# A change to a kernel

A Trainium2 kernel in raw Bass. Each change is traced through the code before it is run; then its result is given, and at the end why.

## The inputs

From the reference program:

~~~python
kernel_name = 'mk_seq_postln_d1_jaxref_r8_59e7ca'
~~~

The reference program's inputs, by name, type and shape:

~~~text
L0_attn_x: float32 [32, 256, 128]
L0_attn_W_in: float32 [512, 128]
L0_attn_conv_w: float32 [256, 1, 4]
L0_attn_conv_b: float32 [256]
L0_attn_W_x: float32 [33, 256]
L0_attn_A_log: float32 [256, 16]
L0_attn_D_param: float32 [256]
L0_attn_W_dt: float32 [256, 1]
L0_attn_b_dt: float32 [256]
L0_attn_W_out: float32 [128, 256]
L0_ffn_w1_w: float32 [512, 128]
L0_ffn_w1_s: float32 [512]
L0_ffn_w2_w: float32 [512, 128]
L0_ffn_w2_s: float32 [512]
L0_ffn_h1_w: float32 [512, 512]
L0_ffn_h1_s: float32 [512]
L0_ffn_h2_w: float32 [512, 512]
L0_ffn_h2_s: float32 [512]
L0_ffn_w3_w: float32 [128, 512]
L0_ffn_w3_s: float32 [128]
~~~

## The kernel

This version passes the check below. Parts that the changes do not touch are left out, as marked.

~~~python
from contextlib import ExitStack
import numpy as np
import concourse.bass as bass
from concourse import mybir
F32 = mybir.dt.float32
ALU = mybir.AluOpType
ACT = mybir.ActivationFunctionType
P = 128
SEQS, SEQ, DM = 32, 256, 128
DI, NS, TAPS = 256, 16, 4
NC = DI // P
HID = 512
NH = HID // P
TB = 512
NT = TB // P
PER = TB // SEQ
NB = SEQS * SEQ // TB
SN, SD = 8, 16
NG = NS // SN
GT = 4
GROUPS = NG * DI // SD // GT
TILES = GROUPS * GT
STEPS = TILES // 2
HALF = STEPS // NC
PARITIES = 2
LOADS = NC * PARITIES
SLOTS = 3
DA_RING = 8
H_PAIRS = 4
P_PAIRS = 4
AHEAD = 6
EPS = 1e-5
CW, CB, DP, WD, BD = 0, 4, 5, 6, 7
CHP = 8
def states_of(k):
    return (0, 0, 1, 1, 1, 1, 0, 0)[k]
def build(nc, xT, xtok, win, wx, chp, alog, cwrow, sel, wout, w1, w2, h1, h2, w3, scales, w3s, ident_in, out):
    with ExitStack() as ctx:
        def sb(name, shape, dt=F32):
            return ctx.enter_context(nc.sbuf_tensor(name, shape, dt))
        def ps(name, shape):
            return ctx.enter_context(nc.psum_tensor(name, shape, F32))
        def sem(name):
            return ctx.enter_context(nc.semaphore(name))
        win_sb = sb("win_sb", [P, 2 * DI])
        wc1 = sb("wc1", [P, TAPS, P])
# ... lines 47 to 53 left out
        chp_sb = sb("chp_sb", [P, NC, CHP])
# ... lines 55 to 59 left out
        mhalf, eps = sb("mhalf", [P, NT]), sb("eps", [P, NT])
        xT_sb = sb("xT_sb", [P, TB])
        xtok_sb = sb("xtok_sb", [P, NT, DM])
        conv = sb("conv", [P, TB])
        xs = sb("xs", [P, 2, NC, TB])
        zs = sb("zs", [P, 2, NC, TB])
        rows = sb("rows", [P, P])
        soft = sb("soft", [P, NC, TB])
        dts = sb("dts", [P, NC, TB])
        xds = sb("xds", [P, NC, TB])
        brep = sb("brep", [P, 2, NG, TB])
        crep = sb("crep", [P, 2, NG, TB])
        dtr = sb("dtr", [P, SLOTS, GT, TB])
        xdr = sb("xdr", [P, SLOTS, GT, TB])
# ... lines 74 to 85 left out
        yo = r2
# ... lines 87 to 90 left out
        scr_rows = nc.dram_tensor("scr_rows", [2, 2 * NS, TB], F32, kind="Internal").ap()
        scr_dt = nc.dram_tensor("scr_dt", [2, NC, PARITIES, SD, GT, TB], F32, kind="Internal").ap()
        scr_xd = nc.dram_tensor("scr_xd", [2, NC, PARITIES, SD, GT, TB], F32, kind="Internal").ap()
        U = [ps(f"U{i}", [P, TB]) for i in range(2)]
        X = ps("X", [P, TB])
        Y = [ps(f"Y{c}", [P, TB]) for c in range(NC)]
        G = [ps(f"G{i}", [P, TB]) for i in range(3)]
# ... lines 98 to 102 left out
        s_dt0, s_xd0 = sem("s_dt0"), sem("s_xd0")
        s_xT, s_xtok = sem("s_xT"), sem("s_xtok")
        s_ip, s_conv0, s_tap, s_c1, s_xs = sem("s_ip"), sem("s_conv0"), sem("s_tap"), sem("s_c1"), sem("s_xs")
        s_z, s_zc, s_zs = sem("s_z"), sem("s_zc"), sem("s_zs")
        s_pr, s_rows, s_store = sem("s_pr"), sem("s_rows"), sem("s_store")
        s_b = [[sem(f"s_b{par}{g}") for g in range(NG)] for par in range(2)]
        s_c = [[sem(f"s_c{par}{g}") for g in range(NG)] for par in range(2)]
        s_dtb, s_pre, s_soft, s_dt, s_xd = sem("s_dtb"), sem("s_pre"), sem("s_soft"), sem("s_dt"), sem("s_xd")
        s_dts = [sem(f"s_dts{c}") for c in range(NC)]
        s_xds = [sem(f"s_xds{c}") for c in range(NC)]
        s_dtr = [sem(f"s_dtr{i}") for i in range(SLOTS)]
        s_xdr = [sem(f"s_xdr{i}") for i in range(SLOTS)]
        s_X, s_start = sem("s_X"), sem("s_start")
        s_dA, s_u, s_h, s_p, s_y = sem("s_dA"), sem("s_u"), sem("s_h"), sem("s_p"), sem("s_y")
        s_gate, s_op = sem("s_gate"), sem("s_op")
# ... lines 118 to 123 left out
        s_r2, s_l2, s_rs2, s_yo, s_out = sem("s_r2"), sem("s_l2"), sem("s_rs2"), sem("s_yo"), sem("s_out")
        def halves(x):
            return x.rearrange("p (s t) -> p s t", s=PER)
        def flat(x):
            return x.rearrange("p a b -> p (a b)")
        def tile_of(x, t):
            return x[:, t * P:(t + 1) * P]
        G0, G1, G2, Y0, Y1 = G[0][:], G[1][:], G[2][:], Y[0][:], Y[1][:]
        BROWS0, BDT0 = U[1][:], G2
        BROWS, BDT = G1, G2
        BZ, BC1 = G2, G1
        BOUT, BX1, BW3 = Y1, Y1, G0
        BGATE = (G2, G1, Y1, G2)
        BUP = (Y1, G2, G1, G0)
        BH1 = (G0, G1, G2, G0)
        BH2 = (G1, G2, G0, G1)
        BLAST = (U[0][:], U[1][:], X[:], Y0)
        def bank_in(b):
            return G0 if b < 2 else Y0
        def rows_of(b, t):
            return scr_rows[b % 2, :, t * P:(t + 1) * P]
        def load_of(k):
            c, i = divmod(k, GROUPS // NC)
            return c, i % PARITIES, i < PARITIES
        def group_no(b, c, e):
            return LOADS * b + PARITIES * c + e
        def slot_of(b, k):
            c, e, _ = load_of(k)
            return group_no(b, c, e) % SLOTS
        def rounds(run):
            for j in range(NB + 2):
                run(j, j < NB, j + 2 < NB, j + 1 < NB, 1 <= j <= NB, j >= 2)
        block = ctx.enter_context(nc.Block())
        @block.sync
        def _(sp):
            def load_xT(b):
                sp.dma_start(xT_sb[:], xT[:, bass.ts(b, TB)]).then_inc(s_xT, 16)
            def store_rows(b, ts):
                for t in ts:
                    sp.dma_start(rows_of(b, t), rows[t * 2 * NS:(t + 1) * 2 * NS, :]).then_inc(s_store, 16)
            def spread_rows(b):
                for g in (0, 1):
                    for o, s_o, at in ((brep, s_b, 0), (crep, s_c, NS)):
                        piece = scr_rows[b % 2, at + g * SN:at + (g + 1) * SN, :]
                        sp.dma_start(o[:, b % 2, g, :], piece.unsqueeze(1).to_broadcast([SN, SD, TB])).then_inc(s_o[b % 2][g], 16)
            def store_steps(b, c, scr, x, s_stored):
                to = scr[b % 2, c].rearrange("e d q t -> q (e d) t")
                sp.dma_start(to, x[:, c, :]).then_inc(s_stored[c], 16)
            def spread_steps(b, c, e, scr, o, s_o):
                slot = group_no(b, c, e) % SLOTS
                piece = scr[b % 2, c, e].rearrange("d q t -> d (q t)")
                sp.dma_start(flat(o[:, slot, :, :]), piece.unsqueeze(0).to_broadcast([SN, SD, GT * TB])).then_inc(s_o[slot], 16)
            load_xT(0)
            sp.dma_start(wc1[:], cwrow.to_broadcast([P, TAPS * P])).then_inc(s_cw, 16)
            sp.dma_start(wx_sb[:], wx.rearrange("(c p) m -> p c m", p=P)).then_inc(s_wx, 16)
            sp.dma_start(ident[:], ident_in).then_inc(s_ident, 16)
            sp.dma_start(sel_sb[:], sel).then_inc(s_sel, 16)
            sp.dma_start(sc_sb[:], scales).then_inc(s_weights, 16)
            sp.dma_start(wout_sb[:], wout.rearrange("(c p) m -> p c m", p=P)).then_inc(s_weights, 16)
            sp.wait_ge(s_rows, 1)
            store_rows(0, range(0, NT, 2))
            sp.wait_ge(s_store, 16 * NT)
            spread_rows(0)
            for c in range(NC):
                for scr, x, s_x, s_stored in ((scr_dt, dts, s_dt, s_dts), (scr_xd, xds, s_xd, s_xds)):
                    sp.wait_ge(s_x, 1 + c)
                    store_steps(0, c, scr, x, s_stored)
                for e in range(PARITIES if c == 0 else 1):
                    sp.wait_ge(s_dts[c], 16)
                    spread_steps(0, c, e, scr_dt, dtr, s_dtr)
                    sp.wait_ge(s_xds[c], 16)
                    spread_steps(0, c, e, scr_xd, xdr, s_xdr)
                if c == 0:
                    sp.wait_ge(s_z, 2)
                    load_xT(1)
            sp.dma_start(w1_sb[:], w1).then_inc(s_weights, 16)
            sp.dma_start(w2_sb[:], w2).then_inc(s_weights, 16)
            sp.dma_start(h1_sb[:], h1.rearrange("(c p) m -> p c m", p=P)).then_inc(s_weights, 16)
# ... lines 202 to 204 left out
            def run(j, scan, intake, front, back, tail):
                I, A, F, T = j + 2, j + 1, j - 1, j - 2
                if scan and j > 0:
                    sp.wait_ge(s_u, TILES * j)
                    spread_steps(j, 1, 0, scr_xd, xdr, s_xdr)
                if scan:
                    sp.wait_ge(s_dA, TILES * j + 3 * GT)
                    spread_steps(j, 1, 1, scr_dt, dtr, s_dtr)
                if intake:
                    sp.wait_ge(s_c1, A + 1)
                    sp.wait_ge(s_z, 2 * A + 2)
                    load_xT(I)
                if scan:
                    if back:
                        sp.wait_ge(s_r1, F + 1)
                    sp.dma_start(xtok_sb[:], xtok[bass.ts(j, TB), :].rearrange("(t p) m -> p t m", p=P)).then_inc(s_xtok, 16)
                    sp.wait_ge(s_u, TILES * j + 3 * GT)
                    spread_steps(j, 1, 1, scr_xd, xdr, s_xdr)
                if front:
                    sp.wait_ge(s_rows, A + 1)
                    store_rows(A, range(NT))
                    sp.wait_ge(s_store, 16 * NT * (A + 1))
                    spread_rows(A)
                if tail:
                    sp.wait_ge(s_yo, T + 1)
                    sp.dma_start(out[bass.ts(T, TB), :].rearrange("(t p) m -> p t m", p=P), yo[:]).then_inc(s_out, 16)
                if front:
                    sp.wait_ge(s_dt, 2 * A + 1)
                    store_steps(A, 0, scr_dt, dts, s_dts)
                    sp.wait_ge(s_xd, 2 * A + 1)
                    store_steps(A, 0, scr_xd, xds, s_xds)
                    sp.wait_ge(s_dts[0], 16 * (A + 1))
                    spread_steps(A, 0, 0, scr_dt, dtr, s_dtr)
                    sp.wait_ge(s_xds[0], 16 * (A + 1))
                    spread_steps(A, 0, 0, scr_xd, xdr, s_xdr)
                    sp.wait_ge(s_dA, TILES * j + 7 * GT)
                    spread_steps(A, 0, 1, scr_dt, dtr, s_dtr)
                    sp.wait_ge(s_dt, 2 * A + 2)
                    store_steps(A, 1, scr_dt, dts, s_dts)
                    sp.wait_ge(s_xd, 2 * A + 2)
                    store_steps(A, 1, scr_xd, xds, s_xds)
                    sp.wait_ge(s_u, TILES * j + 7 * GT)
                    spread_steps(A, 0, 1, scr_xd, xdr, s_xdr)
                    sp.wait_ge(s_dts[1], 16 * (A + 1))
                    sp.wait_ge(s_dA, TILES * A)
                    spread_steps(A, 1, 0, scr_dt, dtr, s_dtr)
                    sp.wait_ge(s_xds[1], 16 * (A + 1))
            rounds(run)
            sp.wait_ge(s_out, 16 * NB)
        @block.gpsimd
        def _(pool):
            def add_dt(b, c):
                pool.wait_ge(s_soft, 2 * b)
                nc.gpsimd.tensor_tensor(dts[:, c, :], dts[:, c, :], soft[:, c, :], ALU.add).then_inc(s_dt, 1)
            def times_dt(b, c):
                pool.wait_ge(s_dt, 2 * b + 1 + c)
                pool.wait_ge(s_xs, 2 * b + 1 + c)
                if b > 0:
                    pool.wait_ge(s_xds[c], 16 * b)
                nc.gpsimd.tensor_tensor(xds[:, c, :], dts[:, c, :], xs[:, b % 2, c, :], ALU.mult).then_inc(s_xd, 1)
            def output_term(b, v):
                g = states_of(v // 2)
                if v in (0, HALF // 2):
                    pool.wait_ge(s_c[b % 2][g], 16 * (b // 2 + 1))
                if v >= P_PAIRS or b > 0:
                    pool.wait_ge(s_y, GROUPS * b + (v - P_PAIRS) // 2 + 1)
                pool.wait_ge(s_h, TILES * b + 2 * v + 2)
                hs, qs = 2 * (v % H_PAIRS), 2 * (v % P_PAIRS)
                nc.gpsimd.tensor_tensor(pb[:, qs:qs + 2, :], hb[:, hs:hs + 2, :],
                                        crep[:, b % 2, g:g + 1, :].to_broadcast([P, 2, TB]), ALU.mult).then_inc(s_p, 1)
            def rsqrt(mv, ve, rs, s_l, s_rs, b):
                pool.wait_ge(s_l, 2 * b + 2)
                nc.gpsimd.tensor_tensor(ve[:], mv[:, :, 1], eps[:], ALU.add).then_inc(s_rs, 1)
                pool.wait_ge(s_rs, 2 * b + 1)
                nc.gpsimd.tensor_tensor(rs[:], ve[:], mhalf[:], ALU.pow).then_inc(s_rs, 1)
            def normalise(o, r, mv, ve, rs, s_l, s_rs, s_cent, s_o, b):
                rsqrt(mv, ve, rs, s_l, s_rs, b)
                nc.gpsimd.tensor_tensor(o[:], r[:], mv[:, :, 0:1].to_broadcast([P, NT, DM]), ALU.subtract).then_inc(s_cent, 1)
                pool.wait_ge(s_rs, 2 * b + 2)
                pool.wait_ge(s_cent, b + 1)
                nc.gpsimd.tensor_tensor(o[:], o[:], rs[:].unsqueeze(2).to_broadcast([P, NT, DM]), ALU.mult).then_inc(s_o, 1)
            nc.gpsimd.memset(mhalf[:], -0.5).then_inc(s_zero, 1)
            nc.gpsimd.memset(eps[:], EPS).then_inc(s_zero, 1)
            pool.wait_ge(s_win, 16)
            pool.wait_ge(s_cw, 16)
            nc.gpsimd.tensor_tensor(wc1[:], wc1[:], win_sb[:, P:DI].unsqueeze(1).to_broadcast([P, TAPS, P]), ALU.mult).then_inc(s_wc1, 1)
            pool.wait_ge(s_soft0, 4)
            pool.wait_ge(s_dt, 1)
            nc.gpsimd.tensor_tensor(dts[:, 1, :], dts[:, 1, :], soft[:, 1, :], ALU.add).then_inc(s_dt, 1)
            pool.wait_ge(s_xd, 1)
            times_dt(0, 1)
            def run(j, scan, intake, front, back, tail):
                I, A, F, T = j + 2, j + 1, j - 1, j - 2
                for v in range(STEPS):
                    if v == 4 and back:
                        rF = r1[:, F % 2, :, :]
                        normalise(rF, rF, mv1, ve1, rs1, s_l1, s_rs1, s_cent1, s_x1, F)
                    if v == 10 and tail:
                        if j == NB + 1:
                            rsqrt(mv2, ve2, rs2, s_l2, s_rs2, T)
                            continue
                        normalise(yo, r2, mv2, ve2, rs2, s_l2, s_rs2, s_cent2, s_yo, T)
                    if v in (7, 8) and back:
                        for m in range(2 * (v - 7), 2 * (v - 7) + 2):
                            pool.wait_ge(s_sg, 4 * F + 1 + m)
                            pool.wait_ge(s_upc, 4 * F + 1 + m)
                            nc.gpsimd.tensor_tensor(hid[:, m, :], hid[:, m, :], up[:, m, :], ALU.mult).then_inc(s_hid, 1)
                    if v == 11 and front:
                        add_dt(A, 0)
                        times_dt(A, 0)
                    if v == 12 and front:
                        add_dt(A, 1)
                    if v == 13 and front:
                        times_dt(A, 1)
                    if scan:
                        output_term(j, v)
            rounds(run)
        @block.scalar
        def _(act):
            def decay(b, u):
                k, q = divmod(u, GT)
                c, e, fresh = load_of(k)
                slot = slot_of(b, k)
                if fresh and q == 0:
                    act.wait_ge(s_dtr[slot], 16 * (group_no(b, c, e) // SLOTS + 1))
                if u >= DA_RING or b > 0:
                    act.wait_ge(s_h, TILES * b + u - DA_RING + 1)
                nc.scalar.activation(halves(dA[:, u % DA_RING, :])[:, :, 1:SEQ], halves(dtr[:, slot, q, :])[:, :, 1:SEQ],
                                     ACT.Exp, scale=negA[:, u:u + 1]).then_inc(s_dA, 1)
            def fill_X(b, i):
                g = i % 2
                if i < 2:
                    act.wait_ge(s_b[b % 2][g], 16 * (b // 2 + 1))
                if b > 0 or i > 0:
                    act.wait_ge(s_u, TILES * b + (0, 2 * GT, 6 * GT)[i])
                nc.scalar.activation(X[:], brep[:, b % 2, g, :], ACT.Copy).then_inc(s_X, 1)
            def conv_first(b):
                act.wait_ge(s_ip, b + 1)
                nc.scalar.activation(conv[:], bank_in(b), ACT.Identity, bias=chp_sb[:, 0, CB:CB + 1],
                                     scale=chp_sb[:, 0, CW + TAPS - 1:CW + TAPS]).then_inc(s_conv0, 1)
            def silu_conv(b, c):
                if c == 0:
                    act.wait_ge(s_tap, 3 * b + 3)
                    last = nc.scalar.activation(xs[:, b % 2, 0, :], conv[:], ACT.Silu)
                else:
                    act.wait_ge(s_c1, b + 1)
                    last = nc.scalar.activation(xs[:, b % 2, 1, :], BC1, ACT.Silu, bias=chp_sb[:, 1, CB:CB + 1])
                last.then_inc(s_xs, 1)
            def copy_z(b, c):
                act.wait_ge(s_z, 2 * b + 1 + c)
                nc.scalar.activation(zs[:, b % 2, c, :], BZ, ACT.Copy).then_inc(s_zc, 1)
            def silu_z(b):
                act.wait_ge(s_zc, 2 * b + 2)
                z = flat(zs[:, b % 2, :, :])
                nc.scalar.activation(z, z, ACT.Silu).then_inc(s_zs, 1)
            def copy_rows(b):
                act.wait_ge(s_pr, b + 1)
                if b > 0:
                    act.wait_ge(s_store, 16 * NT * b)
                nc.scalar.activation(rows[:], (BROWS if b else BROWS0)[:, 0:P], ACT.Copy).then_inc(s_rows, 1)
            def softplus_pre(b):
                act.wait_ge(s_dtb, b + 1)
                for c in range(NC):
                    act.wait_ge(s_dts[c], 16 * b)
                    act.wait_ge(s_xd, 2 * b - 1 + c)
                    for f, o in ((ACT.Abs, soft), (ACT.Relu, dts)):
                        nc.scalar.activation(o[:, c, :], BDT, f, bias=chp_sb[:, c, BD:BD + 1],
                                             scale=chp_sb[:, c, WD:WD + 1]).then_inc(s_pre, 1)
            def softplus_ln(b):
                a = flat(soft)
                act.wait_ge(s_pre, 4 * b)
                nc.scalar.activation(a, a, ACT.Exp, scale=-1.0).then_inc(s_soft, 1)
                act.wait_ge(s_soft, 2 * b - 1)
                nc.scalar.activation(a, a, ACT.Ln, bias=1.0).then_inc(s_soft, 1)
            def softplus_part(c, f):
                o = soft if f == ACT.Abs else dts
                nc.scalar.activation(o[:, c, :], BDT0, f, bias=chp_sb[:, c, BD:BD + 1],
                                     scale=chp_sb[:, c, WD:WD + 1]).then_inc(s_pre0, 1)
            def softplus_rest(c):
                act.wait_ge(s_pre0, 2 * c + 2)
                nc.scalar.activation(soft[:, c, :], soft[:, c, :], ACT.Exp, scale=-1.0).then_inc(s_soft0, 1)
                act.wait_ge(s_soft0, 2 * c + 1)
                nc.scalar.activation(soft[:, c, :], soft[:, c, :], ACT.Ln, bias=1.0).then_inc(s_soft0, 1)
            def gelu(o, kind, banks, s_in, s_done, b, ms):
                for m in ms:
                    act.wait_ge(s_in, 4 * b + 1 + m)
                    nc.scalar.activation(o[:, m, :], banks[m], ACT.Gelu, scale=sc_sb[:, kind, m:m + 1]).then_inc(s_done, 1)
            nc.scalar.dma_start(win_sb[:], win).then_inc(s_win, 16)
            nc.scalar.dma_start(chp_sb[:], chp).then_inc(s_chp, 16)
            nc.scalar.dma_start(negA[:], alog).then_inc(s_alog, 16)
            act.preload_act_table_set("silu_and_others")
            act.wait_ge(s_chp, 16)
            conv_first(0)
            silu_conv(0, 1)
            silu_conv(0, 0)
            act.preload_act_table_set("natural_log_exp_and_others")
            copy_rows(0)
            act.wait_ge(s_rows, 1)
            for t in range(1, NT, 2):
                nc.scalar.dma_start(rows_of(0, t), rows[t * 2 * NS:(t + 1) * 2 * NS, :]).then_inc(s_store, 16)
            act.wait_ge(s_dtb, 1)
            softplus_part(0, ACT.Abs)
# ... lines 407 to 411 left out
            act.wait_ge(s_alog, 16)
            nc.scalar.activation(negA[:], negA[:], ACT.Exp).then_inc(s_aexp, 1)
            act.wait_ge(s_aexp, 1)
            nc.scalar.mul(negA[:], negA[:], -1.0).then_inc(s_aneg, 1)
# ... lines 416 to 422 left out
            def run(j, scan, intake, front, back, tail):
                I, A, F, T = j + 2, j + 1, j - 1, j - 2
                if j == 1:
                    act.wait_ge(s_weights, 16 * 8)
                for v in range(STEPS):
                    for u in (2 * v + AHEAD, 2 * v + AHEAD + 1):
                        if u < TILES and scan:
                            decay(j, u)
                        if u >= TILES and front:
                            decay(A, u - TILES)
                    if v == 3 and scan:
                        fill_X(j, 1)
                    if v == 11 and scan:
                        fill_X(j, 2)
                    if v == 0 and j == 0:
                        conv_first(1)
                    if v == 1 and tail:
                        gelu(g2, 3, BH2, s_h2, s_g2, T, (0, 1))
                    if v == 3 and front:
                        copy_z(A, 0)
                    if v == 4 and tail:
                        gelu(g2, 3, BH2, s_h2, s_g2, T, (2, 3))
                    if v == 5 and front:
                        copy_z(A, 1)
                    if v == 6:
                        if back:
                            act.wait_ge(s_x1t, F + 1)
                            nc.scalar.activation(x1T[:], BX1, ACT.Copy).then_inc(s_x1c, 1)
                        if front:
                            silu_conv(A, 0)
                            silu_conv(A, 1)
                        if j == 0:
                            silu_z(0)
                        for m in range(NH) if back else ():
                            act.wait_ge(s_ga, 4 * F + 1 + m)
                            nc.scalar.activation(hid[:, m, :], BGATE[m], ACT.Silu,
                                                 scale=sc_sb[:, 0, m:m + 1]).then_inc(s_sg, 1)
                            act.wait_ge(s_up, 4 * F + 1 + m)
                            nc.scalar.activation(up[:, m, :], BUP[m], ACT.Copy,
                                                 scale=sc_sb[:, 1, m:m + 1]).then_inc(s_upc, 1)
                        if front:
                            silu_z(A)
                            act.preload_act_table_set("natural_log_exp_and_others")
                    if v == 9 and front:
                        copy_rows(A)
                        softplus_pre(A)
                    if v == 10 and front:
                        softplus_ln(A)
                    if v == 11 and intake:
                        conv_first(I)
                    if v == 12 and back:
                        gelu(g1, 2, BH1, s_h1, s_g1, F, (0, 1))
                    if v == 14 and back:
                        gelu(g1, 2, BH1, s_h1, s_g1, F, (2, 3))
                    if v == 15 and front:
                        fill_X(A, 0)
            rounds(run)
        @block.vector
        def _(dve):
            def taps(b):
                for s in range(1, TAPS):
                    k = TAPS - 1 - s
                    if s == 1:
                        dve.wait_ge(s_conv0, b + 1)
                    else:
                        dve.wait_ge(s_tap, 3 * b + s - 1)
                    acc = halves(conv[:])[:, :, s:SEQ]
                    nc.vector.scalar_tensor_tensor(out=acc, in0=halves(bank_in(b))[:, :, 0:SEQ - s],
                                                   scalar=chp_sb[:, 0, CW + k:CW + k + 1], in1=acc,
                                                   op0=ALU.mult, op1=ALU.add).then_inc(s_tap, 1)
            def gate(b, c):
                dve.wait_ge(s_y, GROUPS * b + GROUPS // NC * (c + 1))
                dve.wait_ge(s_zs, b + 1)
                if b > 0:
                    dve.wait_ge(s_op, b)
                nc.vector.tensor_tensor(gT[:, c, :], Y[c][:], zs[:, b % 2, c, :], ALU.mult).then_inc(s_gate, 1)
            def stats(r, st, mv, s_r, s_l, b):
                dve.wait_ge(s_r, b + 1)
                for t in range(NT):
                    last = nc.vector.bn_stats(st[:, t, :], r[:, t, :])
                last.then_inc(s_l, 1)
                dve.wait_ge(s_l, 2 * b + 1)
                nc.vector.memset(taker[:], 0.0)
                for t in range(NT):
                    last = nc.vector.bn_aggr(mv[:, t, :], st[:, t, :])
                last.then_inc(s_l, 1)
# ... lines 509 to 520 left out
            def run(j, scan, intake, front, back, tail):
                I, A, F, T = j + 2, j + 1, j - 1, j - 2
                for v in range(STEPS):
# ... lines 524 to 576 left out
                    elif v == 5 and tail:
                        dve.wait_ge(s_w3, T + 1)
                        if T > 0:
                            dve.wait_ge(s_out, 16 * T)
                        nc.vector.tensor_tensor(flat(r2[:]), BW3, flat(x1[:, T % 2, :, :]), ALU.add).then_inc(s_r2, 1)
                        stats(r2, st2, mv2, s_r2, s_l2, T)
                    if v == 9 and scan:
# ... lines 584 to 588 left out
        def _(pe):
            def in_proj(b):
                nc.tensor.matmul(bank_in(b), win_sb[:, 0:P], xT_sb[:], start=True, stop=True).then_inc(s_ip, 1)
            def in_conv(b):
                for s in range(TAPS):
                    last = nc.tensor.matmul(halves(BC1)[:, :, s:SEQ], wc1[:, TAPS - 1 - s, :],
                                            halves(xT_sb[:])[:, :, 0:SEQ - s], start=(s == 0), stop=(s == TAPS - 1),
                                            skip_group_check=True)
                last.then_inc(s_c1, 1)
            def z_proj(b, c):
                nc.tensor.matmul(BZ, win_sb[:, DI + c * P:DI + (c + 1) * P], xT_sb[:], start=True, stop=True).then_inc(s_z, 1)
            def rows_proj(b):
                for c in (0, 1) if b else (1, 0):
                    pe.wait_ge(s_xs, (2 * b + 1 + c) if b else 2 - c)
                    for t in range(NT):
                        quarter = slice(t * 2 * NS, (t + 1) * 2 * NS)
                        last = nc.tensor.matmul((BROWS if b else BROWS0)[quarter, 0:P], wx_sb[:, c, 0:2 * NS],
                                                tile_of(xs[:, b % 2, c, :], t), start=(c == (0 if b else 1)),
                                                stop=(c == (1 if b else 0)), skip_group_check=True,
                                                tile_position=(0, t * 2 * NS))
                last.then_inc(s_pr, 1)
            def dt_proj(b):
                for c in range(NC):
                    last = nc.tensor.matmul(BDT if b else BDT0, wx_sb[:, c, 2 * NS:2 * NS + 1].to_broadcast([P, P]),
                                            xs[:, b % 2, c, :], start=(c == 0), stop=(c == NC - 1))
                last.then_inc(s_dtb, 1)
            def start_sum(b, c):
                if b > 0:
                    pe.wait_ge(s_gate, 2 * b - 1 + c)
                pe.wait_ge(s_xs, 2 * b + 1 + c)
                nc.tensor.matmul(Y[c][:], diagD[:, c, :], xs[:, b % 2, c, :], start=True, stop=False,
                                 skip_group_check=True).then_inc(s_start, 1)
            def sum_group(b, k):
                c, e, _ = load_of(k)
                pe.wait_ge(s_p, STEPS * b + 2 * k + 2)
                for q in range(GT):
                    rows32 = slice(q * 2 * SD, (q + 1) * 2 * SD)
                    last = nc.tensor.matmul(Y[c][rows32, :], sel_sb[:, e, :], pb[:, (GT * k + q) % (2 * P_PAIRS), :],
                                            start=False, stop=(k % (GROUPS // NC) == GROUPS // NC - 1),
                                            skip_group_check=True, tile_position=(0, q * 2 * SD))
                last.then_inc(s_y, 1)
            def hidden(to, w, m, x, s_x, s_done, b):
                for k in range(NH):
                    if m == 0:
                        pe.wait_ge(s_x, 4 * b + 1 + k)
                    last = nc.tensor.matmul(to, w[:, k, m * P:(m + 1) * P], x[:, k, :], start=(k == 0), stop=(k == NH - 1))
                last.then_inc(s_done, 1)
            def gate_proj(b, m):
                nc.tensor.matmul(BGATE[m], w1_sb[:, m * P:(m + 1) * P], x1T[:], start=True, stop=True).then_inc(s_ga, 1)
            def up_proj(b, m):
                nc.tensor.matmul(BUP[m], w2_sb[:, m * P:(m + 1) * P], x1T[:], start=True, stop=True).then_inc(s_up, 1)
            def down_last(b):
                pe.wait_ge(s_g2, 4 * b + 4)
                for t in range(NT):
                    for k in range(NH):
                        last = nc.tensor.matmul(BLAST[t][:, 0:P], tile_of(g2[:, k, :], t), w3_sb[:, k, :],
                                                start=(k == 0), stop=(k == NH - 1), skip_group_check=True)
                    last.then_inc(s_w3t, 1)
            def down(b):
                pe.wait_ge(s_w3s, 1)
                pe.wait_ge(s_g2, 4 * b + 4)
                for k in range(NH):
                    for t in range(NT):
                        last = nc.tensor.matmul(tile_of(BW3, t), tile_of(g2[:, k, :], t), w3_sb[:, k, :],
                                                start=(k == 0 and t == 0), stop=(k == NH - 1), skip_group_check=True)
                last.then_inc(s_w3, 1)
            def out_proj(b):
                pe.wait_ge(s_gate, 2 * b + 2)
                for t in range(NT):
                    for c in range(NC):
                        last = nc.tensor.matmul(tile_of(BOUT, t), tile_of(gT[:, c, :], t), wout_sb[:, c, :],
                                                start=(t == 0 and c == 0), stop=(c == NC - 1), skip_group_check=True)
                last.then_inc(s_op, 1)
            def turn_x1(b):
                pe.wait_ge(s_x1, b + 1)
                for t in range(NT):
                    last = nc.tensor.transpose(tile_of(BX1, t), x1[:, b % 2, t, :], ident[:])
                last.then_inc(s_x1t, 1)
# ... lines 667 to 681 left out
            def run(j, scan, intake, front, back, tail):
                I, A, F, T = j + 2, j + 1, j - 1, j - 2
                if j == 1:
                    pe.wait_ge(s_weights, 16 * 8)
                for v in range(STEPS):
# ... lines 687 to 690 left out
                    if v == 0 and j == 0:
                        pe.wait_ge(s_xT, 16 * 2)
                        pe.wait_ge(s_tap, 3)
                        in_proj(1)
                    if v == 0 and tail and j != NB:
                        hidden(BH2[1], h2_sb, 1, g1, s_g1, s_h2, T)
                    if v == 1 and tail and j != NB:
                        hidden(BH2[2], h2_sb, 2, g1, s_g1, s_h2, T)
                    if v == 2 and scan:
                        if j > 0 and front:
                            pe.wait_ge(s_tap, 3 * A + 3)
                        start_sum(j, 0)
                    if v == 2 and front:
                        if tail:
                            pe.wait_ge(s_g2, 4 * T + 2)
                        elif back:
                            pe.wait_ge(s_pre, 4 * j)
                        else:
                            pe.wait_ge(s_zc, 2)
# ... lines 710 to 720 left out
                            down_last(T)
                        else:
                            down(T)
                    if v == 5 and front:
                        if j == 0:
                            pe.wait_ge(s_xs, 2)
                        elif not tail:
                            pe.wait_ge(s_rows, j + 1)
                        in_conv(A)
                    if v == 5 and back:
                        turn_x1(F)
                    if v == 6 and back:
                        pe.wait_ge(s_x1c, F + 1)
                        if front:
                            pe.wait_ge(s_zc, 2 * A + 2)
                        gate_proj(F, 0)
                        up_proj(F, 0)
                        if front:
                            pe.wait_ge(s_xs, 2 * A + 2)
                        gate_proj(F, 1)
                        pe.wait_ge(s_sg, 4 * F + 1)
                        up_proj(F, 1)
                    if v == 7 and back:
# ... lines 744 to 751 left out
                        elif front:
                            pe.wait_ge(s_tap, 3 * A + 3)
                        up_proj(F, 3)
                    if v == 8 and front:
                        if back:
                            pe.wait_ge(s_upc, 4 * F + 3)
                        else:
                            pe.wait_ge(s_xs, 2 * A + 2)
                        rows_proj(A)
                        if back:
                            pe.wait_ge(s_sg, 4 * F + 4)
# ... lines 763 to 772 left out
                    if v == 10 and back:
                        if front:
                            pe.wait_ge(s_rows, A + 1)
                        hidden(BH1[1], h1_sb, 1, hid, s_hid, s_h1, F)
                    if v == 10 and intake:
                        pe.wait_ge(s_xT, 16 * I + 16)
                        pe.wait_ge(s_gate, 2 * j + 1)
                        in_proj(I)
                    if v == 11 and back:
                        if front:
                            pe.wait_ge(s_pre, 4 * A)
                        hidden(BH1[2], h1_sb, 2, hid, s_hid, s_h1, F)
                    if v == 12 and back:
# ... lines 786 to 794 left out
def kernel(L0_attn_x, L0_attn_W_in, L0_attn_conv_w, L0_attn_conv_b, L0_attn_W_x, L0_attn_A_log, L0_attn_D_param,
# ... lines 796 to 799 left out
    def arr(a):
        return np.asarray(a)
    def chan(a, k):
        return arr(a).reshape(NC, P, k).transpose(1, 0, 2)
# ... lines 804 to 824 left out
    for name, a in ins.items():
        arrays[f"{name}_d"] = np.ascontiguousarray(a)
        args[name] = nc.dram_tensor(f"{name}_d", list(a.shape), mybir.dt.from_np(arrays[f"{name}_d"].dtype),
                                    kind="ExternalInput").ap()
    args["out"] = nc.dram_tensor("out_d", [SEQS * SEQ, DM], F32, kind="ExternalOutput").ap()
# ... lines 830 to 833 left out
~~~

## The check

Each version is built for the chip and then run in the instruction-level simulator with its race detector on. The run must end, and the outputs must be finite and agree with the reference within bounds. A version can fail by a data race, a semaphore race, a deadlock, NaN or inf, wrong values, a read of memory that it has not written, or a refusal by the build. The simulator fills memory that was never written with NaN and refuses most reads of bytes that still belong to an earlier tile.

## Change 1, to the kernel above

~~~diff
--- before.py
+++ after.py
@@ -60,7 +60,7 @@
         mhalf, eps = sb("mhalf", [P, NT]), sb("eps", [P, NT])
         xT_sb = sb("xT_sb", [P, TB])
         xtok_sb = sb("xtok_sb", [P, NT, DM])
-        conv = sb("conv", [P, TB])
+        conv = sb("conv", [P, NC, TB])
         xs = sb("xs", [P, 2, NC, TB])
         zs = sb("zs", [P, 2, NC, TB])
         rows = sb("rows", [P, P])
@@ -103,6 +103,7 @@
         s_dt0, s_xd0 = sem("s_dt0"), sem("s_xd0")
         s_xT, s_xtok = sem("s_xT"), sem("s_xtok")
         s_ip, s_conv0, s_tap, s_c1, s_xs = sem("s_ip"), sem("s_conv0"), sem("s_tap"), sem("s_c1"), sem("s_xs")
+        s_conv1 = sem("s_conv1")
         s_z, s_zc, s_zs = sem("s_z"), sem("s_zc"), sem("s_zs")
         s_pr, s_rows, s_store = sem("s_pr"), sem("s_rows"), sem("s_store")
         s_b = [[sem(f"s_b{par}{g}") for g in range(NG)] for par in range(2)]
@@ -131,7 +132,7 @@
         G0, G1, G2, Y0, Y1 = G[0][:], G[1][:], G[2][:], Y[0][:], Y[1][:]
         BROWS0, BDT0 = U[1][:], G2
         BROWS, BDT = G1, G2
-        BZ, BC1 = G2, G1
+        BZ = G2
         BOUT, BX1, BW3 = Y1, Y1, G0
         BGATE = (G2, G1, Y1, G2)
         BUP = (Y1, G2, G1, G0)
@@ -140,6 +141,8 @@
         BLAST = (U[0][:], U[1][:], X[:], Y0)
         def bank_in(b):
             return G0 if b < 2 else Y0
+        def bank_c1(b):
+            return G1 if b < 2 else Y0
         def rows_of(b, t):
             return scr_rows[b % 2, :, t * P:(t + 1) * P]
         def load_of(k):
@@ -161,8 +164,8 @@
             def store_rows(b, ts):
                 for t in ts:
                     sp.dma_start(rows_of(b, t), rows[t * 2 * NS:(t + 1) * 2 * NS, :]).then_inc(s_store, 16)
-            def spread_rows(b):
-                for g in (0, 1):
+            def spread_rows(b, gs):
+                for g in gs:
                     for o, s_o, at in ((brep, s_b, 0), (crep, s_c, NS)):
                         piece = scr_rows[b % 2, at + g * SN:at + (g + 1) * SN, :]
                         sp.dma_start(o[:, b % 2, g, :], piece.unsqueeze(1).to_broadcast([SN, SD, TB])).then_inc(s_o[b % 2][g], 16)
@@ -183,19 +186,28 @@
             sp.wait_ge(s_rows, 1)
             store_rows(0, range(0, NT, 2))
             sp.wait_ge(s_store, 16 * NT)
-            spread_rows(0)
-            for c in range(NC):
-                for scr, x, s_x, s_stored in ((scr_dt, dts, s_dt, s_dts), (scr_xd, xds, s_xd, s_xds)):
-                    sp.wait_ge(s_x, 1 + c)
-                    store_steps(0, c, scr, x, s_stored)
-                for e in range(PARITIES if c == 0 else 1):
-                    sp.wait_ge(s_dts[c], 16)
-                    spread_steps(0, c, e, scr_dt, dtr, s_dtr)
-                    sp.wait_ge(s_xds[c], 16)
-                    spread_steps(0, c, e, scr_xd, xdr, s_xdr)
-                if c == 0:
-                    sp.wait_ge(s_z, 2)
-                    load_xT(1)
+            spread_rows(0, (0,))
+            sp.wait_ge(s_dt, 1)
+            store_steps(0, 0, scr_dt, dts, s_dts)
+            sp.wait_ge(s_xd, 1)
+            store_steps(0, 0, scr_xd, xds, s_xds)
+            sp.wait_ge(s_dts[0], 16)
+            spread_steps(0, 0, 0, scr_dt, dtr, s_dtr)
+            sp.wait_ge(s_xds[0], 16)
+            spread_steps(0, 0, 0, scr_xd, xdr, s_xdr)
+            spread_steps(0, 0, 1, scr_dt, dtr, s_dtr)
+            spread_steps(0, 0, 1, scr_xd, xdr, s_xdr)
+            spread_rows(0, (1,))
+            sp.wait_ge(s_z, 2)
+            load_xT(1)
+            sp.wait_ge(s_dt, 2)
+            store_steps(0, 1, scr_dt, dts, s_dts)
+            sp.wait_ge(s_xd, 2)
+            store_steps(0, 1, scr_xd, xds, s_xds)
+            sp.wait_ge(s_dts[1], 16)
+            spread_steps(0, 1, 0, scr_dt, dtr, s_dtr)
+            sp.wait_ge(s_xds[1], 16)
+            spread_steps(0, 1, 0, scr_xd, xdr, s_xdr)
             sp.dma_start(w1_sb[:], w1).then_inc(s_weights, 16)
             sp.dma_start(w2_sb[:], w2).then_inc(s_weights, 16)
             sp.dma_start(h1_sb[:], h1.rearrange("(c p) m -> p c m", p=P)).then_inc(s_weights, 16)
@@ -223,11 +235,6 @@
                 if front:
                     sp.wait_ge(s_rows, A + 1)
                     store_rows(A, range(NT))
-                    sp.wait_ge(s_store, 16 * NT * (A + 1))
-                    spread_rows(A)
-                if tail:
-                    sp.wait_ge(s_yo, T + 1)
-                    sp.dma_start(out[bass.ts(T, TB), :].rearrange("(t p) m -> p t m", p=P), yo[:]).then_inc(s_out, 16)
                 if front:
                     sp.wait_ge(s_dt, 2 * A + 1)
                     store_steps(A, 0, scr_dt, dts, s_dts)
@@ -237,14 +244,21 @@
                     spread_steps(A, 0, 0, scr_dt, dtr, s_dtr)
                     sp.wait_ge(s_xds[0], 16 * (A + 1))
                     spread_steps(A, 0, 0, scr_xd, xdr, s_xdr)
+                    sp.wait_ge(s_store, 16 * NT * (A + 1))
+                    spread_rows(A, (0,))
                     sp.wait_ge(s_dA, TILES * j + 7 * GT)
                     spread_steps(A, 0, 1, scr_dt, dtr, s_dtr)
+                    spread_rows(A, (1,))
                     sp.wait_ge(s_dt, 2 * A + 2)
                     store_steps(A, 1, scr_dt, dts, s_dts)
+                    sp.wait_ge(s_u, TILES * j + 7 * GT)
+                    spread_steps(A, 0, 1, scr_xd, xdr, s_xdr)
                     sp.wait_ge(s_xd, 2 * A + 2)
                     store_steps(A, 1, scr_xd, xds, s_xds)
-                    sp.wait_ge(s_u, TILES * j + 7 * GT)
-                    spread_steps(A, 0, 1, scr_xd, xdr, s_xdr)
+                if tail:
+                    sp.wait_ge(s_yo, T + 1)
+                    sp.dma_start(out[bass.ts(T, TB), :].rearrange("(t p) m -> p t m", p=P), yo[:]).then_inc(s_out, 16)
+                if front:
                     sp.wait_ge(s_dts[1], 16 * (A + 1))
                     sp.wait_ge(s_dA, TILES * A)
                     spread_steps(A, 1, 0, scr_dt, dtr, s_dtr)
@@ -254,7 +268,7 @@
         @block.gpsimd
         def _(pool):
             def add_dt(b, c):
-                pool.wait_ge(s_soft, 2 * b)
+                pool.wait_ge(s_soft, 4 * b - 4 + 2 * c + 2)
                 nc.gpsimd.tensor_tensor(dts[:, c, :], dts[:, c, :], soft[:, c, :], ALU.add).then_inc(s_dt, 1)
             def times_dt(b, c):
                 pool.wait_ge(s_dt, 2 * b + 1 + c)
@@ -299,7 +313,7 @@
                     if v == 4 and back:
                         rF = r1[:, F % 2, :, :]
                         normalise(rF, rF, mv1, ve1, rs1, s_l1, s_rs1, s_cent1, s_x1, F)
-                    if v == 10 and tail:
+                    if v == 13 and tail:
                         if j == NB + 1:
                             rsqrt(mv2, ve2, rs2, s_l2, s_rs2, T)
                             continue
@@ -309,12 +323,12 @@
                             pool.wait_ge(s_sg, 4 * F + 1 + m)
                             pool.wait_ge(s_upc, 4 * F + 1 + m)
                             nc.gpsimd.tensor_tensor(hid[:, m, :], hid[:, m, :], up[:, m, :], ALU.mult).then_inc(s_hid, 1)
-                    if v == 11 and front:
+                    if v == 9 and front:
                         add_dt(A, 0)
                         times_dt(A, 0)
+                    if v == 11 and front:
+                        add_dt(A, 1)
                     if v == 12 and front:
-                        add_dt(A, 1)
-                    if v == 13 and front:
                         times_dt(A, 1)
                     if scan:
                         output_term(j, v)
@@ -340,16 +354,17 @@
                 nc.scalar.activation(X[:], brep[:, b % 2, g, :], ACT.Copy).then_inc(s_X, 1)
             def conv_first(b):
                 act.wait_ge(s_ip, b + 1)
-                nc.scalar.activation(conv[:], bank_in(b), ACT.Identity, bias=chp_sb[:, 0, CB:CB + 1],
+                nc.scalar.activation(conv[:, 0, :], bank_in(b), ACT.Identity, bias=chp_sb[:, 0, CB:CB + 1],
                                      scale=chp_sb[:, 0, CW + TAPS - 1:CW + TAPS]).then_inc(s_conv0, 1)
+            def copy_conv(b):
+                act.wait_ge(s_c1, b + 1)
+                nc.scalar.activation(conv[:, 1, :], bank_c1(b), ACT.Identity, bias=chp_sb[:, 1, CB:CB + 1]).then_inc(s_conv1, 1)
             def silu_conv(b, c):
                 if c == 0:
                     act.wait_ge(s_tap, 3 * b + 3)
-                    last = nc.scalar.activation(xs[:, b % 2, 0, :], conv[:], ACT.Silu)
                 else:
-                    act.wait_ge(s_c1, b + 1)
-                    last = nc.scalar.activation(xs[:, b % 2, 1, :], BC1, ACT.Silu, bias=chp_sb[:, 1, CB:CB + 1])
-                last.then_inc(s_xs, 1)
+                    act.wait_ge(s_conv1, b + 1)
+                nc.scalar.activation(xs[:, b % 2, c, :], conv[:, c, :], ACT.Silu).then_inc(s_xs, 1)
             def copy_z(b, c):
                 act.wait_ge(s_z, 2 * b + 1 + c)
                 nc.scalar.activation(zs[:, b % 2, c, :], BZ, ACT.Copy).then_inc(s_zc, 1)
@@ -362,20 +377,17 @@
                 if b > 0:
                     act.wait_ge(s_store, 16 * NT * b)
                 nc.scalar.activation(rows[:], (BROWS if b else BROWS0)[:, 0:P], ACT.Copy).then_inc(s_rows, 1)
-            def softplus_pre(b):
+            def softplus(b, c):
                 act.wait_ge(s_dtb, b + 1)
-                for c in range(NC):
-                    act.wait_ge(s_dts[c], 16 * b)
-                    act.wait_ge(s_xd, 2 * b - 1 + c)
-                    for f, o in ((ACT.Abs, soft), (ACT.Relu, dts)):
-                        nc.scalar.activation(o[:, c, :], BDT, f, bias=chp_sb[:, c, BD:BD + 1],
-                                             scale=chp_sb[:, c, WD:WD + 1]).then_inc(s_pre, 1)
-            def softplus_ln(b):
-                a = flat(soft)
-                act.wait_ge(s_pre, 4 * b)
-                nc.scalar.activation(a, a, ACT.Exp, scale=-1.0).then_inc(s_soft, 1)
-                act.wait_ge(s_soft, 2 * b - 1)
-                nc.scalar.activation(a, a, ACT.Ln, bias=1.0).then_inc(s_soft, 1)
+                act.wait_ge(s_dts[c], 16 * b)
+                act.wait_ge(s_xd, 2 * b - 1 + c)
+                for f, o in ((ACT.Abs, soft), (ACT.Relu, dts)):
+                    nc.scalar.activation(o[:, c, :], BDT, f, bias=chp_sb[:, c, BD:BD + 1],
+                                         scale=chp_sb[:, c, WD:WD + 1]).then_inc(s_pre, 1)
+                act.wait_ge(s_pre, 4 * b - 4 + 2 * c + 2)
+                nc.scalar.activation(soft[:, c, :], soft[:, c, :], ACT.Exp, scale=-1.0).then_inc(s_soft, 1)
+                act.wait_ge(s_soft, 4 * b - 4 + 2 * c + 1)
+                nc.scalar.activation(soft[:, c, :], soft[:, c, :], ACT.Ln, bias=1.0).then_inc(s_soft, 1)
             def softplus_part(c, f):
                 o = soft if f == ACT.Abs else dts
                 nc.scalar.activation(o[:, c, :], BDT0, f, bias=chp_sb[:, c, BD:BD + 1],
@@ -395,7 +407,9 @@
             act.preload_act_table_set("silu_and_others")
             act.wait_ge(s_chp, 16)
             conv_first(0)
-            silu_conv(0, 1)
+            act.wait_ge(s_c1, 1)
+            nc.scalar.activation(xs[:, 0, 1, :], bank_c1(0), ACT.Silu, bias=chp_sb[:, 1, CB:CB + 1]).then_inc(s_xs, 1)
+            act.sem_inc(s_conv1, 1)
             silu_conv(0, 0)
             act.preload_act_table_set("natural_log_exp_and_others")
             copy_rows(0)
@@ -425,6 +439,10 @@
                 if j == 1:
                     act.wait_ge(s_weights, 16 * 8)
                 for v in range(STEPS):
+                    if v == 10 and scan:
+                        fill_X(j, 2)
+                    if v == 15 and front:
+                        fill_X(A, 0)
                     for u in (2 * v + AHEAD, 2 * v + AHEAD + 1):
                         if u < TILES and scan:
                             decay(j, u)
@@ -432,16 +450,19 @@
                             decay(A, u - TILES)
                     if v == 3 and scan:
                         fill_X(j, 1)
-                    if v == 11 and scan:
-                        fill_X(j, 2)
                     if v == 0 and j == 0:
                         conv_first(1)
+                    if v == 2 and j == 0:
+                        copy_conv(1)
                     if v == 1 and tail:
                         gelu(g2, 3, BH2, s_h2, s_g2, T, (0, 1))
                     if v == 3 and front:
                         copy_z(A, 0)
                     if v == 4 and tail:
                         gelu(g2, 3, BH2, s_h2, s_g2, T, (2, 3))
+                    if v == 4 and front:
+                        silu_conv(A, 0)
+                        silu_conv(A, 1)
                     if v == 5 and front:
                         copy_z(A, 1)
                     if v == 6:
@@ -449,8 +470,7 @@
                             act.wait_ge(s_x1t, F + 1)
                             nc.scalar.activation(x1T[:], BX1, ACT.Copy).then_inc(s_x1c, 1)
                         if front:
-                            silu_conv(A, 0)
-                            silu_conv(A, 1)
+                            silu_z(A)
                         if j == 0:
                             silu_z(0)
                         for m in range(NH) if back else ():
@@ -461,21 +481,20 @@
                             nc.scalar.activation(up[:, m, :], BUP[m], ACT.Copy,
                                                  scale=sc_sb[:, 1, m:m + 1]).then_inc(s_upc, 1)
                         if front:
-                            silu_z(A)
                             act.preload_act_table_set("natural_log_exp_and_others")
-                    if v == 9 and front:
+                    if v == 7 and front:
                         copy_rows(A)
-                        softplus_pre(A)
-                    if v == 10 and front:
-                        softplus_ln(A)
+                        softplus(A, 0)
+                    if v == 8 and front:
+                        softplus(A, 1)
                     if v == 11 and intake:
                         conv_first(I)
                     if v == 12 and back:
                         gelu(g1, 2, BH1, s_h1, s_g1, F, (0, 1))
                     if v == 14 and back:
                         gelu(g1, 2, BH1, s_h1, s_g1, F, (2, 3))
-                    if v == 15 and front:
-                        fill_X(A, 0)
+                    if v == 15 and intake:
+                        copy_conv(I)
             rounds(run)
         @block.vector
         def _(dve):
@@ -486,7 +505,7 @@
                         dve.wait_ge(s_conv0, b + 1)
                     else:
                         dve.wait_ge(s_tap, 3 * b + s - 1)
-                    acc = halves(conv[:])[:, :, s:SEQ]
+                    acc = halves(conv[:, 0, :])[:, :, s:SEQ]
                     nc.vector.scalar_tensor_tensor(out=acc, in0=halves(bank_in(b))[:, :, 0:SEQ - s],
                                                    scalar=chp_sb[:, 0, CW + k:CW + k + 1], in1=acc,
                                                    op0=ALU.mult, op1=ALU.add).then_inc(s_tap, 1)
@@ -591,7 +610,7 @@
                 nc.tensor.matmul(bank_in(b), win_sb[:, 0:P], xT_sb[:], start=True, stop=True).then_inc(s_ip, 1)
             def in_conv(b):
                 for s in range(TAPS):
-                    last = nc.tensor.matmul(halves(BC1)[:, :, s:SEQ], wc1[:, TAPS - 1 - s, :],
+                    last = nc.tensor.matmul(halves(bank_c1(b))[:, :, s:SEQ], wc1[:, TAPS - 1 - s, :],
                                             halves(xT_sb[:])[:, :, 0:SEQ - s], start=(s == 0), stop=(s == TAPS - 1),
                                             skip_group_check=True)
                 last.then_inc(s_c1, 1)
@@ -692,13 +711,15 @@
                         pe.wait_ge(s_xT, 16 * 2)
                         pe.wait_ge(s_tap, 3)
                         in_proj(1)
+                    if v == 1 and j == 0:
+                        in_conv(1)
                     if v == 0 and tail and j != NB:
                         hidden(BH2[1], h2_sb, 1, g1, s_g1, s_h2, T)
                     if v == 1 and tail and j != NB:
                         hidden(BH2[2], h2_sb, 2, g1, s_g1, s_h2, T)
                     if v == 2 and scan:
                         if j > 0 and front:
-                            pe.wait_ge(s_tap, 3 * A + 3)
+                            pe.wait_ge(s_conv1, A + 1)
                         start_sum(j, 0)
                     if v == 2 and front:
                         if tail:
@@ -721,12 +742,6 @@
                             down_last(T)
                         else:
                             down(T)
-                    if v == 5 and front:
-                        if j == 0:
-                            pe.wait_ge(s_xs, 2)
-                        elif not tail:
-                            pe.wait_ge(s_rows, j + 1)
-                        in_conv(A)
                     if v == 5 and back:
                         turn_x1(F)
                     if v == 6 and back:
@@ -735,8 +750,8 @@
                             pe.wait_ge(s_zc, 2 * A + 2)
                         gate_proj(F, 0)
                         up_proj(F, 0)
-                        if front:
-                            pe.wait_ge(s_xs, 2 * A + 2)
+                        if not tail:
+                            pe.wait_ge(s_rows, j + 1)
                         gate_proj(F, 1)
                         pe.wait_ge(s_sg, 4 * F + 1)
                         up_proj(F, 1)
@@ -756,7 +771,7 @@
                         if back:
                             pe.wait_ge(s_upc, 4 * F + 3)
                         else:
-                            pe.wait_ge(s_xs, 2 * A + 2)
+                            pe.wait_ge(s_conv1, 2)
                         rows_proj(A)
                         if back:
                             pe.wait_ge(s_sg, 4 * F + 4)
@@ -778,6 +793,9 @@
                         pe.wait_ge(s_xT, 16 * I + 16)
                         pe.wait_ge(s_gate, 2 * j + 1)
                         in_proj(I)
+                    if v == 13 and intake:
+                        pe.wait_ge(s_tap, 3 * I + 3)
+                        in_conv(I)
                     if v == 11 and back:
                         if front:
                             pe.wait_ge(s_pre, 4 * A)
~~~

### Trace

1. Hunks in order.
 - `conv` becomes `[P, NC, TB]`, which adds 2 KiB per partition. New semaphore `s_conv1`.
 - `BC1` goes; `bank_c1(b)` is G1 for b<2 and Y0 after that.
 - SP: `spread_rows` takes a group list; the block 0 prologue is unrolled; in `run`, the row spreads, the `xdr` spread and the `out` store move.
 - Pool: `add_dt` waits on new `s_soft` counts; tail normalise moves from v 10 to 13; dt work moves to v 9, 11, 12.
 - ACT: `conv_first` writes `conv[:, 0, :]`; `copy_conv` is new; softplus runs per channel half; the prologue adds `sem_inc`; `fill_X`, `silu_conv`, `copy_rows` and softplus run earlier; `silu_z(A)` moves ahead of `silu_z(0)`.
 - DVE: taps use `conv[:, 0, :]`.
 - PE: `in_conv` moves to v 1 (j=0) and to v 13 (intake); waits change at v 2, 6 and 8.

2. G1 at the start. `in_conv(1)` at j=0, v=1 overwrites G1, which the prologue Silu of block 0 reads. Is that read finished? The wait `s_xs >= 2` at v 5 is removed. `rows_proj(0)` waits `2 - c`, that is `s_xs >= 1` for c=1 and 2 for c=0, earlier on the same queue, as the prologue stores need its rows. The Silu is the first `s_xs` increment, so the read is ordered. `rows_proj(1)` into G1 waits `s_conv1 >= 2`: one from `sem_inc`, one from `copy_conv(1)`.

3. Y0 for b>=2. In round 0, I=2: `in_proj(2)` waits `s_gate >= 1`. `conv_first(2)` and the taps read Y0. `in_conv(2)` waits `s_tap >= 9`, and the taps themselves wait for `s_conv0 >= 3`, so both readers are done. `copy_conv(2)` raises `s_conv1` to 3, and in round 1 PE waits `A + 1 = 3` before `start_sum(1, 0)`. A middle round j=5 gives I=7, `s_tap >= 24`, then `s_conv1 >= 8` in round 6. The last intake, j=13 with NB=16, has I=15, awaited in round 14. Where DVE calls `taps(I)` is left out, so whether the v 13 wait could stall PE cannot be settled from print.

4. `xT_sb`. `load_xT(I)` waits `s_c1 >= A+1` and `s_z >= 2A+2`; `in_conv(A)` now comes a round earlier, so the wait is met sooner and remains correct.

5. Softplus counts. For b=1, c=0: `s_pre` reaches 2 and the wait is 2; Exp gives `s_soft` 1, waited as 1; Ln gives 2, and `add_dt(1, 0)` waits 2. For c=1: `s_pre` 4, `s_soft` 3, then 4, and `add_dt` waits 4. For b=15 the base is 56 and the last wait is 60. `s_dts[c] >= 16*b` and `s_xd >= 2b-1+c` keep the previous dts and soft halves safe. Consistent.

6. Ring slots on SP. Is `spread_steps(A,0,0)` too early now that the pool computes dt at v 9? Group 4A reuses the slot of 4j+1, last read at tile 15. Pool has passed `output_term(j, 8)`, which waits `s_h >= 32j+18`, before `times_dt(A, 0)` raises `s_xd`, so tiles through 17 were consumed. For dtr, ACT at v 7 has issued decays to u=21 ahead of softplus, and its queue is strict FIFO. (A,0,1) waits 28 on both `s_dA` and `s_u`; the slot's last tile is 27. Ordered.

7. Could ACT at v 7 stall the others? `copy_rows(A)` needs `rows_proj(A)` at PE v 8. Decays to u=21 cover pool steps through v 10, and pool pairs through v 8 run before `add_dt(A, 0)`. PE through v 8 should need at most group 3, pool v 7; the printed lines show no cycle, the group calls being left out. `fill_X(j, 2)` at v 10 waits `s_u >= 32j+24`; decays to 25 are already issued, so that wait can be met too.

8. `silu_z` at j=0, ACT v 6. Old order:
`if j == 0: silu_z(0)` and, after the gate loop, `silu_z(A)`. New order:
`if front: silu_z(A)` then `if j == 0: silu_z(0)`.
Each ends with `.then_inc(s_zs, 1)`. With A=1, the first increment comes from the Silu on `zs[:, 1]` and the second from the Silu on `zs[:, 0]`.
The consumer is `gate(0, c)`: `dve.wait_ge(s_zs, b + 1)` is `s_zs >= 1`, then it reads `zs[:, 0, c, :]`. That wait is now met when block 1's Silu ends, before block 0's in-place Silu is known to have ended, or even started.

9. Does another chain close step 8 for `gate(0, 0)`? Its other printed wait is `s_y >= 4`, from group 3, which needs `s_p >= 8`, pool v 0..7, `s_h >= 16` and decays to u=15. ACT issues u=14, 15 at v 4. PE's printed waits up to there, `s_tap`, `s_zc`, `s_conv1 >= 2` and `s_xs`, come from ACT work at v 5 or earlier, and `s_xT` from SP's `load_xT(1)`. On DVE, scans through v 9 need dA through u=19, issued at ACT v 6 ahead of the Silus, since the decay loop comes before them in the body. The first ACT events after `silu_z(0)` are decay 20 at v 7, `s_rows` 2, softplus and `fill_X(0, 2)`. None is a printed condition of group 3 or of this gate. For `b > 0` only, `s_op` is awaited, so it does not apply.

10. Is the gate early enough for that to matter? PE's `in_proj(2)` at v 10 of round 0 waits `s_gate >= 1`, and a DVE branch `v == 9 and scan` stands at the end of the body with its contents left out. So the gate runs mid-round, near the tile 19 or 20 boundary. ACT FIFO order makes `silu_z(0)` come after `silu_z(1)`, not before its increment, and engines are otherwise unsynchronised, as the Trainium skill's architecture overview states. The write and the read of `zs[:, 0, 0, :]` are therefore unordered.

11. The rest. Both `s_zs` increments come from one engine in queue order, so the count itself is unambiguous; the fault is in what it stands for. `sem_inc` on `s_conv1` precedes every other increment of it on the same queue. For rounds above 0 only `silu_z(A)` runs, and with `s_zs >= b+1` those gates are covered. The moved `out` store waits `s_yo`, raised at pool v 13, before DVE's `s_out >= 16*T` in the next round. No cycle appears there.

12. Weighing. The swapped `silu_z` calls leave `gate(0, 0)` reading `zs` of block 0 under a semaphore value that block 1's Silu supplies. The missing edge exists on every schedule, whether or not timing makes the data right, and a race detector would be expected to report ACT's write against DVE's read. A stall through the left-out taps position is only possible. The forecast is a data race on `zs`.

Verdict before the run: it fails with a data race (chance of passing: 9 in 100).

### Result

The version failed with a data race.

~~~text
RaceCondition: Single-core race (core 0)
READ(zs) without proper synchronization with prior op WRITE(zs) which is Activation instruction #51, but this READ is only synchronized with Activation instructions through #50.
Prior Instruction I-2275 : ACT Activation wait:S[s_zc]>=2 out=[dt.float32@zs_set:[[2048, 128], [1, 1024]]] in=[dt.float32@zs_set:[[2048, 128], [1, 1024]], 0, 1, 0] func=ActivationFunctionType.Silu  update:S[s_zs]++1
Current Instruction I-4649 : DVE TensorTensor wait:S[s_zs]>=1 out=[dt.float32@gT_set:[[1024, 128], [1, 512]]] in=[dt.float32@Y0_set:[[512, 128], [1, 512]], dt.float32@zs_set:[[2048, 128], [1, 512]]] op=AluOpType.mult  update:S[s_gate]++1
~~~

## Trying a fix

Step 8 found it: Activation #50 is `silu_z(1)`, which supplies `S[s_zs]>=1`, and #51 is `silu_z(0)`, whose `zs` write I-2275 the gate's read I-4649 needs finished. Restoring the call order, so that block 0 raises `s_zs` first, suffices.

~~~diff
--- before.py
+++ after.py
@@ -470,8 +470,8 @@
                             act.wait_ge(s_x1t, F + 1)
                             nc.scalar.activation(x1T[:], BX1, ACT.Copy).then_inc(s_x1c, 1)
+                        if j == 0:
+                            silu_z(0)
                         if front:
                             silu_z(A)
-                        if j == 0:
-                            silu_z(0)
                         for m in range(NH) if back else ():
                             act.wait_ge(s_ga, 4 * F + 1 + m)
~~~

With `silu_z(0)` first, `s_zs` reaches 1 only when the block 0 Silu ends, and 2 when block 1's ends, so `gate(0, c)` and `gate(1, c)` each wait for their own write. Both calls stay ahead of the gate loop, their `s_zc` waits are 2 and then 4, and no count or space changes. The remaining risk is a second fault in the other moved waits, which the race hid; the traced counts make that unlikely. Chance of passing: 88 in 100.

The patched version passed the check.

The patch cures the fault: `s_zs` at 1 now stands for block 0's Silu. The run confirms that no second fault shows in the simulator; the patched version was not run on a chip. Nothing of the change is given up, since `silu_z(A)` stays ahead of the gate loop. Making `gate(0, c)` wait for 2 would also close it, with block 1's Silu awaited too. No run tested the other hunks alone.

## Why change 1 failed

A wait for at least a count says only that so many increments have come, so the increment that announces the data to another engine must be among them, unless another wait or an explicit drain orders the write before the read. This follows from `.then_inc(s_zs, 1)` and `dve.wait_ge(s_zs, b + 1)`, and the message bears it out. The kernel before the change was protected by issue order on ACT: `silu_z(0)` came before `silu_z(A)`.

On a chip. The engines run in parallel and synchronize only through semaphores, as the Trainium skill's architecture overview states. A chip therefore has no ordering here either, and a read that came early would take z before its Silu. Whether the timing brings that about is not run.

The trace in hindsight. Step 8 decided it, and step 9 checked that no other printed wait closes the gap.

Step 4 is false in part: "`in_conv(A)` now comes a round earlier" holds for A of 2 and more, but `in_conv(1)` only moves from v 5 to v 1 of round 0. Step 9 is loose: it lists `s_tap` among waits that come from ACT work, but DVE's `taps` raises it, after ACT's `conv_first`; the step's conclusion stands.

Step 10's placing of the gate "near the tile 19 or 20 boundary" is a guess over left-out DVE lines. Steps 2, 3 and 7 also lean on left-out PE or DVE calls. The stall left open in steps 3 and 7 is settled for the simulator by the patched version, which keeps those lines and passes.

To carry over. When a change reorders instructions that increment one counting semaphore, check for each waiter, the first round included, that its value still covers the increment of the data it reads, or that another wait or an explicit drain orders that write before the read.
